# A change to a kernel

A Trainium2 kernel in raw Bass. Each change is traced through the code before it is run; then its result is given, and at the end why.

## The inputs

From the reference program:

~~~python
kernel_name = 'mk_cond_seq_d2_seqx_r4_3ef755'
~~~

The reference program's inputs, by name, type and shape:

~~~text
x: float32 [16, 256, 256]
itok_B_6_14: int32 [16]
itok_B_34_63: int32 [16]
fside_Bx16xSxS_0: float32 [16, 16, 256, 256]
mask_Bx1xSxS_bk0: bool [16, 1, 256, 256]
L0_cond_ln_g: float32 [256]
L0_cond_ln_b: float32 [256]
L0_cond_subj_emb: float32 [32, 64]
L0_cond_hyp_w1: float32 [64, 128]
L0_cond_hyp_b1: float32 [128]
L0_cond_hyp_w2: float32 [128, 128]
L0_cond_hyp_b2: float32 [128]
L0_cond_sty_w1: float32 [128, 64]
L0_cond_sty_b1: float32 [64]
L0_cond_sty_w2: float32 [64, 512]
L0_cond_sty_b2: float32 [512]
L0_cond_router_w: float32 [256, 8]
L0_cond_exp_w1: float32 [8, 256, 1024]
L0_cond_exp_b1: float32 [8, 1024]
L0_cond_exp_w2: float32 [8, 1024, 256]
L0_cond_exp_b2: float32 [8, 256]
L1_cond_W_ada: float32 [256, 512]
L1_cond_b_ada: float32 [512]
L1_cond_Wq: float32 [256, 256]
L1_cond_bq: float32 [256]
L1_cond_Wk: float32 [256, 256]
L1_cond_bk: float32 [256]
L1_cond_Wv: float32 [256, 256]
L1_cond_bv: float32 [256]
L1_cond_Wo: float32 [256, 256]
L1_cond_bo: float32 [256]
L1_cond_W1: float32 [256, 1024]
L1_cond_b1: float32 [1024]
L1_cond_W2: float32 [1024, 256]
L1_cond_b2: float32 [256]
L1_cond_g2: float32 [256]
L1_cond_beta2: float32 [256]
~~~

## The kernel

This version passes the check below. Parts that the changes do not touch are left out, as marked.

~~~python
from contextlib import ExitStack
import numpy as np
import concourse.bass as bass
from concourse import mybir
F32 = mybir.dt.float32
F32R = mybir.dt.float32r
I32 = mybir.dt.int32
U32 = mybir.dt.uint32
U8 = mybir.dt.uint8
ALU = mybir.AluOpType
ACT = mybir.ActivationFunctionType
X = mybir.AxisListType.X
P = 128
B, T, D = 16, 256, 256
J = T // P
C = D // P
E, FF = 8, 1024
F = FF // P
K = 2
H, HD = 16, 16
SUBJ, SE, SH = 32, 64, 128
REGION = B * T + P
TILES = (K * B * T - P) // P + E
# ... lines 24 to 28 left out
IDENT, BELOW, ONES, SLOT, TILE_NO, REGION_ROW, SPREAD, CONSTS = 0, 128, 256, 384, 392, 464, 472, 728
class Steps:
    def __init__(self, eng, sem, base=0):
        self.eng, self.sem, self.at = eng, sem, base
    def did(self, instruction):
        self.at = self.at + 1
        instruction.then_inc(self.sem, 1)
    def then(self, instruction):
        self.did(instruction)
        self.eng.wait_ge(self.sem, self.at)
    def then_alone(self, instruction):
        self.did(instruction)
        wait_alone(self.eng, self.sem, self.at)
def wait_alone(eng, sem, value):
    if isinstance(value, int):
        eng.wait_ge(sem, value)
    else:
        value = eng.to_reg(value)
        eng.wait_ge(sem, 1)
        eng.wait_ge(sem, value)
def wait_free(eng, sem, value, alone=False):
    if isinstance(value, int):
        if value > 0:
            eng.wait_ge(sem, value)
    elif alone:
        wait_alone(eng, sem, value)
    else:
        eng.wait_ge(sem, value)
def exists(n):
    return not isinstance(n, int) or 0 <= n < B
# ... lines 59 to 69 left out
def spread(ap, shape, at):
    return ap.unsqueeze(at).to_broadcast(shape)
def condition_and_route(nc, ctx, io, keep):
    sems = {}
    def sem(name):
        if name not in sems:
            sems[name] = ctx.enter_context(nc.semaphore(name))
        return sems[name]
    def sb(name, shape, dt=F32):
        return ctx.enter_context(nc.sbuf_tensor(name, shape, dt))
    def bank(name):
        return ctx.enter_context(nc.psum_tensor(name, [P, 512], F32))
# ... lines 82 to 85 left out
    slot8 = const[:, SLOT:SLOT + E]
    region_row = const[:, REGION_ROW:REGION_ROW + E]
    gates, out_row = keep["gates"], keep["out_row"]
# ... lines 89 to 92 left out
    xin = [sb(f"xin{i}", [P, J, D]) for i in range(2)]
    row_stats = sb("row_stats", [P, J, 6])
    row_mv = sb("row_mv", [P, J, 2])
    row_rstd = sb("row_rstd", [P, J])
    col_stats = sb("col_stats", [P, C, 6])
    col_mv = sb("col_mv", [P, C, 2])
    col_rstd = sb("col_rstd", [P, C])
    col_scale = sb("col_scale", [P, C])
    col_mean_s = sb("col_mean_s", [P, C])
    col_shift = sb("col_shift", [P, C])
    minus_half = sb("minus_half", [P, 2])
    gamma = sb("gamma", [P, C, B])
    beta = sb("beta", [P, C, B])
    columns = sb("columns", [P, 2, C * T])
    hT, h2T = [columns[:, i, :].rearrange("p (c t) -> p c t", c=C) for i in range(2)]
    token_rows = sb("token_rows", [P, 2, J * D])
    h2 = [token_rows[:, i, :].rearrange("p (j d) -> p j d", j=J) for i in range(2)]
    logits = sb("logits", [P, J, E])
    best = sb("best", [P, J, E])
    best_at = sb("best_at", [P, J, E], U32)
    gap = sb("gap", [P, J])
    gap_exp = sb("gap_exp", [P, J])
    gap_sum = sb("gap_sum", [P, J])
    chosen = sb("chosen", [P, K, J])
    onehot = sb("onehot", [P, K * J, E])
    picked = sb("picked", [P, J, E])
    count = sb("count", [P, E])
    rank_base = sb("rank_base", [P, J, E])
    count_mid = sb("count_mid", [P, E])
    rank_sel = sb("rank_sel", [P, K * J, E])
    row_f = sb("row_f", [P, K * J])
    row_i = [sb(f"row_i{i}", [P, K * J], U32) for i in range(2)]
    chosen_all = sb("chosen_all", [P, B, K * J])
    row_all = sb("row_all", [P, B, K * J])
# ... lines 127 to 135 left out
    htok = [xin[0][:, i, :] for i in range(2)]
    y = xin[1][:, 0, :]
# ... lines 138 to 149 left out
    ps_logit, ps_rank, ps_back = ps_th0, ps_th1, ps_y
# ... lines 151 to 156 left out
    def w1_piece(e, k):
        start = (k % C) * FF + (k // C) * 512
        return w1[:, bass.ds(e, 1), start:start + 512].rearrange("p e n -> p (e n)")
    def w2_piece(e, k):
        return w2[:, bass.ds(e, 1), k * 512:(k + 1) * 512].rearrange("p e n -> p (e n)")
    block = ctx.enter_context(nc.Block())
    @block.sync
    def _(sp):
        sp.dma_start(const[:], io["const"]).then_inc(consts_in, 16)
        sp.dma_start(vec[:], io["vec"]).then_inc(consts_in, 16)
        for i in range(2):
            sp.dma_start(xin[i][:], x_rows[i]).then_inc(sem(f"x_in{i}"), 16)
# ... lines 169 to 176 left out
        with sp.Fori(1, B // 2) as i:
            for par in range(2):
                wait_alone(sp, sem("xn_ready"), J * (2 * i + par - 1))
                sp.dma_start(xin[par][:], x_rows[bass.ds(2 * i + par, 1)].rearrange("b p j d -> p (b j) d")
                             ).then_inc(sem(f"x_in{par}"), 16)
        for par in range(2):
            sp.wait_ge(sem(f"row_sent{par}"), 16 * K * J * (B // 2))
        sp.wait_ge(sem("pad_sent"), 16 * E)
        sp.wait_ge(sem("tables_ready"), 1)
        def expert_of(t):
            return sp.value_load(tile_tab[0:1, 0, bass.ds(t, 1)], min_val=0, max_val=E - 1)
        def load(tile):
            wait_free(sp, sem("tile_turned"), tile.t - 1, alone=True)
            row = sp.value_load(tile_tab[0:1, 1, bass.ds(tile.t, 1)], min_val=0, max_val=E * REGION - P)
            sp.dma_start(htok[tile.par], dispatch[bass.ds(row, P), :]).then_inc(sem(f"tile_in{tile.par}"), 16)
        def load_b1(tile):
            wait_free(sp, sem("hid_ready"), 2 * (tile.t - 1), alone=True)
            row = io["b1"][bass.ds(expert_of(tile.t), 1), :].rearrange("e n -> (e n)")
            sp.dma_start(b1[tile.par][:], row.partition_broadcast(P)).then_inc(sem(f"b1_in{tile.par}"), 16)
        def load_b2(tile):
            wait_free(sp, sem("y_ready"), tile.t - 1, alone=True)
            row = io["b2"][bass.ds(expert_of(tile.t), 1), :].rearrange("e n -> (e n)")
            sp.dma_start(b2[tile.par][:], row.partition_broadcast(P)).then_inc(sem(f"b2_in{tile.par}"), 16)
        def store(t):
            sp.wait_ge(sem("y_ready"), t + 1)
            sp.dma_start(expert_out[bass.ds(t * P, P), :], y).then_inc(sem("y_sent"), 16)
# ... lines 203 to 215 left out
    def _(pool):
# ... lines 217 to 220 left out
        pool.indirect_dma_start(cond["emb"][0:B, :], None, io["subj_emb"],
                                bass.IndirectOffsetOnAxis(ap=cond["ids"][:, 0:1], axis=0),
                                bounds_check=SUBJ - 1, oob_is_err=False).then_inc(sem("emb_in"), 16)
        def row_rsqrt(b):
            pool.wait_ge(sem("row_var_ready"), b + 1)
            if not (isinstance(b, int) and b == 0):
                pool.wait_ge(sem("xn_ready"), J * b)
            pool.tensor_tensor(row_rstd[:], row_mv[:, :, 1], minus_half[:, 0:J], ALU.pow).then_inc(sem("row_rstd_ready"), 1)
        def col_rsqrt(b):
            pool.wait_ge(sem("col_var_ready"), b + 1)
            pool.tensor_tensor(col_rstd[:], col_mv[:, :, 1], minus_half[:, 0:C], ALU.pow).then_inc(sem("col_rstd_ready"), 1)
        def send_rows(b, par):
            wait_alone(pool, sem("row_i_ready"), b + 1)
            wait_alone(pool, sem("h2_ready"), b + 1)
            for k in range(K):
                for j in range(J):
                    q = k * J + j
                    pool.indirect_dma_start(dispatch, bass.IndirectOffsetOnAxis(ap=row_i[par][:, q:q + 1], axis=0),
                                            h2[par][:, j, :], None,
                                            bounds_check=E * REGION - 1, oob_is_err=False).then_inc(sem(f"row_sent{par}"), 16)
        def step(i, par, rows, cols, routed):
            b = 2 * i + par
            if rows:
                row_rsqrt(b)
            if cols:
                col_rsqrt(b - 1)
            if routed:
# ... lines 248 to 251 left out
        for e in range(E):
            pool.indirect_dma_start(dispatch, bass.IndirectOffsetOnAxis(ap=pad_i[:, e:e + 1], axis=0),
# ... lines 254 to 256 left out
        def body(tile):
            if a_tile(tile.t):
                e = pool.value_load(tile_tab[0:1, 0, bass.ds(tile.t, 1)], min_val=0, max_val=E - 1)
                for k in range(PARTS):
                    wait_alone(pool, sem("w2_upper"), PARTS * tile.t + k + 1)
                    pool.tensor_tensor(w2_part["lo"][:, k, :], w2_piece(e, k), w2_part["hi"][:, k, :].bitcast(F32),
                                       ALU.subtract).then_inc(sem("w2_split"), 1)
        tile_loop(pool, body)
    @block.scalar
    def _(act):
        cond_scalar(nc, act, cond, vec, sem)
        def load_experts(b):
            for dst, src in ((w1, io["w1"]), (w2, io["w2"])):
                dst, src = [ap.rearrange("p e (i n) -> p (e i) n", i=2)[:, bass.ds(b, 1), :] for ap in (dst[:], src)]
                act.dma_start(dst, src).then_inc(sem("w_in"), 16)
        def step(i, par, rows, cols, routed):
            b = 2 * i + par
            if rows:
                load_experts(b)
            if routed:
                act.wait_ge(sem("gap_ready"), b - 1)
                act.activation(gap_exp[:], gap[:], ACT.Exp).then_inc(sem("gap_exp_ready"), 1)
            if rows:
                act.wait_ge(sem("xnT_done"), b + 1)
                if not (isinstance(b, int) and b == 0):
                    act.wait_ge(sem("h2T_ready"), b)
                for c in range(C):
                    act.activation(hT[:, c, :], ps_t[:, c * T:(c + 1) * T], ACT.Identity, bias=vec[:, LN_B + c:LN_B + c + 1],
                                   scale=vec[:, LN_G + c:LN_G + c + 1]).then_inc(sem("hT_ready"), 1)
            if cols:
                p = 1 - par
                own = i if par else i - 1
                act.wait_ge(sem("back_done"), b)
                if not (isinstance(own, int) and own == 0):
                    act.wait_ge(sem(f"row_sent{p}"), 16 * K * J * own)
# ... lines 292 to 302 left out
        def upper_w1(t):
            e = act.value_load(tile_tab[0:1, 0, bass.ds(t, 1)], min_val=0, max_val=E - 1)
            for k in range(PARTS):
                wait_free(act, sem("w1_used"), PARTS * (t - 1) + k + 1, alone=True)
                act.activation(w1_part["hi"][:, k, :], w1_piece(e, k), ACT.Copy).then_inc(sem("w1_upper"), 1)
        def upper_w2(t):
            e = act.value_load(tile_tab[0:1, 0, bass.ds(t, 1)], min_val=0, max_val=E - 1)
            for k in range(PARTS):
                wait_free(act, sem("w2_used"), PARTS * (t - 1) + k + 1, alone=True)
# ... lines 312 to 325 left out
    def _(pe):
# ... lines 327 to 329 left out
        def step(i, par, rows, cols, routed):
            b = 2 * i + par
            if routed:
                pe.wait_ge(sem("picked_ready"), b - 1)
                pe.matmul(ps_rank[:, 0:J * E], below, picked[:].rearrange("p j e -> p (j e)"), start=True, stop=True)
                pe.matmul(ps_rank[:, J * E:2 * J * E], ones, picked[:].rearrange("p j e -> p (j e)"),
                          start=True, stop=True).then_inc(sem("rank_done"), 1)
            if rows:
                pe.wait_ge(sem("xn_ready"), J * (b + 1))
                if not (isinstance(b, int) and b == 0):
                    pe.wait_ge(sem("hT_ready"), C * b)
# ... lines 341 to 343 left out
                last.then_inc(sem("xnT_done"), 1)
            if cols:
                pe.wait_ge(sem("h2T_ready"), b)
                if not (isinstance(b, int) and b == 1):
                    pe.wait_ge(sem("logits_taken"), b - 1)
                for j in range(J):
                    for c in range(C):
                        last = pe.matmul(ps_logit[:, j * E:(j + 1) * E], h2T[:, c, j * P:(j + 1) * P], router[:, c, :],
                                         start=(c == 0), stop=(c == C - 1))
                last.then_inc(sem("logits_done"), 1)
                if not (isinstance(b, int) and b == 1):
                    pe.wait_ge(sem("h2_ready"), b - 1)
                for j in range(J):
                    for c in range(C):
                        last = pe.transpose(ps_back[:, j * D + c * P:j * D + (c + 1) * P], h2T[:, c, j * P:(j + 1) * P], ident)
                last.then_inc(sem("back_done"), 1)
        xin_n = keep["xn"]
        pipeline(pe, step)
        def turn_in(tile):
            t = tile.t
            pe.wait_ge(sem(f"tile_in{tile.par}"), 16 * (tile.before + 1))
            if isinstance(t, int) and t == 0:
                pe.wait_ge(sem("h2_ready"), B)
                pe.wait_ge(sem("hT_ready"), C * B)
            else:
                pe.wait_ge(sem("htokT_split"), t)
            for c in range(C):
                last = pe.transpose(ps_t[:, c * P:(c + 1) * P], htok[tile.par][:, c * P:(c + 1) * P], ident)
            last.then_inc(sem("tile_turned"), 1)
        def up(t):
            pe.wait_ge(sem("htokT_split"), t + 1)
            for k in range(PARTS):
                i, c = k // C, k % C
                pe.wait_ge(sem("w1_split"), PARTS * t + k + 1)
                if c == 0:
                    wait_free(pe, sem("hid_ready"), 2 * t + i - 1)
                for n, (a, b) in enumerate(PASSES):
                    last = pe.matmul(ps_h[i][:, :], htokT[a][:, c, :], w1_part[b][:, k, :],
                                     start=(c == 0 and n == 0), stop=(c == C - 1 and n == 2))
                last.then_inc(sem("w1_used"), 1)
        def turn_hidden(t):
            pe.wait_ge(sem("hid_ready"), 2 * (t + 1))
            wait_free(pe, sem("hidT_split"), 2 * t)
            for f in range(F):
                last = pe.transpose(ps_th[f // 4][:, (f % 4) * P:(f % 4 + 1) * P], hid[:, f * P:(f + 1) * P], ident)
            last.then_inc(sem("hid_turned"), 1)
        def down(t):
            pe.wait_ge(sem("hidT_split"), 2 * (t + 1))
            wait_free(pe, sem("y_ready"), t)
            for k in range(PARTS):
                pe.wait_ge(sem("w2_split"), PARTS * t + k + 1)
                for f in (2 * k, 2 * k + 1):
                    for n, (a, b) in enumerate(PASSES):
                        last = pe.matmul(ps_y[:, 0:D], hidT[a][:, f * P:(f + 1) * P], w2_part[b][:, k, (f % 2) * D:(f % 2 + 1) * D],
                                         start=(f == 0 and n == 0), stop=(f == F - 1 and n == 2))
                last.then_inc(sem("w2_used"), 1)
        def body(tile):
            t = tile.t
            if a_tile(t - 1):
                turn_hidden(t - 1)
            if a_tile(t):
                up(t)
            if a_tile(t + 1):
                turn_in(tile.ahead(1))
            if a_tile(t - 1):
                down(t - 1)
        tile_loop(pe, body)
    @block.vector
    def _(dve):
        xn = keep["xn"]
        dve.wait_ge(consts_in, consts_need)
# ... lines 415 to 512 stand in the diff
        s.then(dve.tensor_tensor(tiles_n[:], count[:], region_row, ALU.subtract))
        dve.tensor_copy(pad_i[:], pad_f[:]).then_inc(sem("pad_ready"), 1)
        s.then(dve.tensor_scalar(tiles_n[:], tiles_n[:], float(P - 1), 1.0 / P, ALU.add, ALU.mult))
        s.then(dve.tensor_scalar(tiles_n[:], tiles_n[:], -(P - 1) / (2.0 * P), MAGIC, ALU.add, ALU.add))
        s.then(dve.tensor_scalar(tiles_n[:], tiles_n[:], -MAGIC, None, ALU.add))
        s.then(dve.tensor_copy(tiles_cum[0][:], tiles_n[:]))
        now = 0
        for shift in (1, 2, 4):
            s.did(dve.tensor_copy(tiles_cum[1 - now][:, 0:shift], tiles_cum[now][:, 0:shift]))
            s.then(dve.tensor_tensor(tiles_cum[1 - now][:, shift:E], tiles_cum[now][:, shift:E], tiles_cum[now][:, 0:E - shift], ALU.add))
            now = 1 - now
        cum = tiles_cum[now]
        s.then(dve.tensor_tensor(delta[:], cum[:], tiles_n[:], ALU.subtract))
        s.then(dve.tensor_scalar(delta[:], delta[:], float(P), None, ALU.mult))
        s.then(dve.tensor_tensor(delta[:], delta[:], region_row, ALU.subtract))
        tile_no = const[0:1, TILE_NO:TILE_NO + TILES]
        s.then(dve.tensor_tensor(tiles, spread(tile_no, [1, TILES, E], 2), spread(cum[0:1, :], [1, TILES, E], 1), ALU.is_ge))
        s.then(dve.tensor_reduce(tile_e[:], tiles, X, ALU.add))
        s.then(dve.tensor_scalar(tile_e[:], tile_e[:], float(E - 1), None, ALU.min))
        s.then(dve.tensor_tensor(tiles, spread(tile_e[:], [1, TILES, E], 2), spread(slot8[0:1, :], [1, TILES, E], 1), ALU.is_equal))
        s.then(dve.tensor_tensor(tiles, tiles, spread(delta[0:1, :], [1, TILES, E], 1), ALU.mult))
        s.did(dve.tensor_reduce(tile_row[:], tiles, X, ALU.add))
        s.then(dve.tensor_scalar(tile_ok[:], tile_no, cum[0:1, E - 1:E], None, ALU.is_lt))
        s.then(dve.scalar_tensor_tensor(tile_row[:], tile_no, float(P), tile_row[:], ALU.mult, ALU.subtract))
        s.then(dve.tensor_tensor(tile_row[:], tile_row[:], tile_ok[:], ALU.mult))
        s.did(dve.tensor_copy(tile_tab[:, 0, :], tile_e[:]))
        dve.tensor_copy(tile_tab[:, 1, :], tile_row[:]).then_inc(sem("tables_ready"), 1)
        dve.wait_ge(sem("h2T_ready"), B)
        every = chosen_all[:].rearrange("p b q -> p (b q)")
        s.then(dve.tensor_tensor(big, spread(every, [P, B * K * J, E], 2), spread(slot8, [P, B * K * J, E], 1), ALU.is_equal))
        s.then(dve.tensor_tensor(big, big, spread(delta[:], [P, B * K * J, E], 1), ALU.mult))
        s.then(dve.tensor_reduce(every, big, X, ALU.add))
        s.then(dve.tensor_tensor(every, every, row_all[:].rearrange("p b q -> p (b q)"), ALU.add))
        s.did(dve.tensor_copy(out_row[:], chosen_all[:]))
        dve.wait_ge(sem("w_in"), 16 * 2 * B)
        dve.wait_ge(sem("tables_ready"), 1)
        def lower_hidden(t):
            for i in range(2):
                dve.wait_ge(sem("hidT_upper"), 2 * t + i + 1)
                cols = slice(i * 512, (i + 1) * 512)
                dve.scalar_tensor_tensor(hidT["lo"][:, cols], ps_th[i][:, :], 0.0, hidT["hi"][:, cols].bitcast(F32),
                                         ALU.max, ALU.subtract).then_inc(sem("hidT_split"), 1)
        def take_hidden(tile, i):
            t = tile.t
            dve.wait_ge(sem("w1_used"), PARTS * t + C * (i + 1))
            if i == 0:
# ... lines 559 to 562 left out
        def lower_w1(t, e, k):
            wait_alone(dve, sem("w1_upper"), PARTS * t + k + 1)
            dve.tensor_tensor(w1_part["lo"][:, k, :], w1_piece(e, k), w1_part["hi"][:, k, :].bitcast(F32),
                              ALU.subtract).then_inc(sem("w1_split"), 1)
        def lower_tokens(t):
            dve.wait_ge(sem("htokT_upper"), t + 1)
            dve.tensor_tensor(htokT["lo"][:], ps_t[:, 0:C * P].rearrange("p (c m) -> p c m", c=C), htokT["hi"][:].bitcast(F32),
                              ALU.subtract).then_inc(sem("htokT_split"), 1)
# ... lines 571 to 576 left out
        def body(tile):
            t = tile.t
            if a_tile(t + 1):
                e = dve.value_load(tile_tab[0:1, 0, bass.ds(t + 1, 1)], min_val=0, max_val=E - 1)
# ... lines 581 to 603 left out
        self.par = offset % 2
        self.before = UNROLL // 2 * round_ + offset // 2
    def ahead(self, n):
        return Tile(self.round, self.offset + n)
def a_tile(t):
    return not isinstance(t, int) or 0 <= t < TILES
# ... lines 610 to 653 left out
        last = pe.matmul(ps_a[:, m * B:(m + 1) * B], w["sty_w2"][:, m * P:(m + 1) * P], w["a3"][:, :], start=True, stop=True)
# ... lines 655 to 661 left out
def cond_scalar(nc, act, w, vec, sem):
# ... lines 663 to 669 left out
    act.activation(w["half"][:], w["turns"][:], ACT.Tanh, scale=0.5).then_inc(sem("tanh_ready"), 1)
def cond_vector(nc, dve, w, vec, ps_a, ps_b, gamma, beta, keep, sem):
    s = Steps(dve, sem("cond_step"))
    dve.wait_ge(sem("cond_in"), 16 * 6)
    s.then(dve.tensor_copy(w["t"][:], w["t_int"][:]))
    s.then(dve.tensor_scalar(w["q"][:], w["t"][:], 0.01, None, ALU.mult))
    s.then(dve.tensor_scalar(w["qh"][:], w["q"][:], 4097.0, None, ALU.mult))
    s.then(dve.tensor_tensor(w["r"][:], w["qh"][:], w["q"][:], ALU.subtract))
    s.then(dve.tensor_tensor(w["qh"][:], w["qh"][:], w["r"][:], ALU.subtract))
    s.then(dve.tensor_tensor(w["ql"][:], w["q"][:], w["qh"][:], ALU.subtract))
    s.then(dve.scalar_tensor_tensor(w["r"][:], w["qh"][:], -100.0, w["t"][:], ALU.mult, ALU.add))
    s.then(dve.scalar_tensor_tensor(w["r"][:], w["ql"][:], -100.0, w["r"][:], ALU.mult, ALU.add))
    s.then(dve.scalar_tensor_tensor(w["q"][:], w["r"][:], 0.01, w["q"][:], ALU.mult, ALU.add))
    s.then(dve.tensor_scalar(w["q"][:], w["q"][:], 4000.0, None, ALU.mult))
    for i in range(2):
        last = dve.tensor_scalar(w["angle"][:, i, :], w["q"][:], vec[:, FREQ:FREQ + 1], None, ALU.mult)
    s.then(last)
    for i in range(2):
        last = dve.tensor_scalar(w["turns"][:, i, :], w["angle"][:, i, :], 1.0 / (2 * np.pi), 0.25 * i, ALU.mult, ALU.add)
# ... lines 689 to 691 left out
    for part in two_pi:
        s.then(dve.scalar_tensor_tensor(w["angle"][:], w["turns"][:], -part, w["angle"][:], ALU.mult, ALU.add))
# ... lines 694 to 704 left out
    for c in range(C):
        dve.tensor_scalar(w["pre"][:, c, :], ps_a[:, c * B:(c + 1) * B], vec[:, STY_B2 + c:STY_B2 + c + 1], None, ALU.add)
        last = dve.tensor_scalar(beta[:, c, :], ps_a[:, (C + c) * B:(C + c + 1) * B], vec[:, STY_B2 + C + c:STY_B2 + C + c + 1], None, ALU.add)
    s.then(last)
    s.then(dve.tensor_scalar(w["neg"][:], w["pre"][:], -1.0, None, ALU.mult))
    dve.tensor_tensor(w["low"][:], w["pre"][:], w["neg"][:], ALU.min).then_inc(sem("low_ready"), 1)
    dve.wait_ge(sem("soft_log_ready"), 1)
    s.then(dve.scalar_tensor_tensor(gamma[:], w["pre"][:], 0.0, w["log"][:], ALU.max, ALU.add))
    s.then(dve.tensor_scalar(gamma[:], gamma[:], 1e-8, None, ALU.add))
    dve.wait_ge(sem("tanh_ready"), 1)
    s.then(dve.tensor_scalar(w["half"][:], w["half"][:], 1.0, 0.5, ALU.add, ALU.mult))
    dve.tensor_tensor(w["wave"][:], w["half"][:], w["turns"][:], ALU.mult).then_inc(sem("wave_ready"), 1)
    dve.wait_ge(sem("cond_product"), 6)
    for c in range(C):
        dve.tensor_scalar(keep["scale"][:, c, :], ps_b[:, c * B:(c + 1) * B], vec[:, ADA_B + c:ADA_B + c + 1], 1.0, ALU.add, ALU.add)
        last = dve.tensor_scalar(keep["shift"][:, c, :], ps_b[:, (C + c) * B:(C + c + 1) * B],
                                 vec[:, ADA_B + C + c:ADA_B + C + c + 1], None, ALU.add)
# ... lines 722 to 727 left out
def transformer(nc, ctx, io, keep):
    sems = {}
    def sem(name):
        if name not in sems:
            sems[name] = ctx.enter_context(nc.semaphore(name))
        return sems[name]
    def sb(name, shape, dt=F32):
        return ctx.enter_context(nc.sbuf_tensor(name, shape, dt))
    def bank(name):
        return ctx.enter_context(nc.psum_tensor(name, [P, 512], F32))
    const, vec, gates, out_row = keep["const"], keep["vec"], keep["gates"], keep["out_row"]
    scale, shift, xn = keep["scale"], keep["shift"], keep["xn"]
# ... lines 740 to 751 left out
    row_now = sb("row_now", [P, K * J], U32)
    gate_now = sb("gate_now", [P, K * J])
    mod_now = sb("mod_now", [P, 2, C])
    x = sb("x", [P, J, D])
    picked_rows = sb("picked_rows", [P, K * J, D])
# ... lines 757 to 781 left out
    hT = h_rows[:]
# ... lines 783 to 797 left out
    def _(sp):
        def load_x(n):
            wait_free(sp, sem("src_read"), n, alone=True)
            sp.dma_start(x[:], x_rows[bass.ds(n, 1)].rearrange("b p j d -> p (b j) d")).then_inc(sem("x2_in"), 16)
        def load_mask(n):
            wait_free(sp, sem("mask_taken"), n, alone=True)
            sp.dma_start(mask[:], mask_rows[bass.ds(n, 1)].rearrange("b p j k -> p (b j) k")).then_inc(sem("mask_in"), 16)
        def load_bias(n, c):
            wait_free(sp, sem("neg_ready"), J * (H * n + CHUNK * (c - RING + 1)), alone=True)
            sp.dma_start(bias[:, c % RING, :, :].rearrange("p h (j k) -> p h j k", j=J),
                         bias_rows[bass.ds(n, 1), :, c * CHUNK:(c + 1) * CHUNK].rearrange("b p h j k -> p (b h) j k")
                         ).then_inc(sem(f"bias_in{c % RING}"), 16)
        def send_parts(n):
            wait_free(sp, sem("stack_in"), 16 * 16 * n, alone=True)
# ... lines 812 to 816 left out
        def bring_stacks(n, par):
# ... lines 818 to 820 left out
            for which, dst, order in (("q", q_stack[par], ("hi", "lo", "hi", "lo")), ("k", k_stack[par], ("hi", "hi", "lo", "lo"))):
                for term, piece in enumerate(order):
                    rows = io[f"{which}_{piece}"].rearrange("(s i d) t -> i d s t", i=2, d=HD)
                    for i in range(2):
                        at = i * 64 + term * HD
                        sp.dma_start(dst[at:at + HD, :, :], rows[i]).then_inc(sem("stack_in"), 16)
        def step(n, par):
            starting = isinstance(n, int) and n < 0
# ... lines 829 to 833 left out
            if exists(n - 2):
                sp.wait_ge(sem("result_ready"), n - 1)
                sp.dma_start(out_rows[bass.ds(n - 2, 1)].rearrange("b p j d -> p (b j) d"), result[:]).then_inc(sem("out_sent"), 16)
# ... lines 837 to 854 left out
    def _(pool):
# ... lines 856 to 860 left out
        def gather(n):
            wait_free(pool, sem("src_read"), n)
            wait_free(pool, sem("xmT_ready"), C * n)
            pool.tensor_copy(gate_now[:], gates[:, bass.ds(n, 1), :, :].rearrange("p b k j -> p (b k j)")).then_inc(sem("entry_cols"), 1)
            pool.tensor_copy(mod_now[:, 0, :], scale[:, :, bass.ds(n, 1)].rearrange("p c b -> p (c b)")).then_inc(sem("entry_cols"), 1)
            pool.tensor_copy(mod_now[:, 1, :], shift[:, :, bass.ds(n, 1)].rearrange("p c b -> p (c b)")).then_inc(sem("entry_cols"), 1)
            pool.tensor_copy(row_now[:], out_row[:, bass.ds(n, 1), :].rearrange("p b q -> p (b q)")).then_inc(sem("entry_cols"), 1)
            wait_alone(pool, sem("entry_cols"), 4 * (n + 1))
            for q in range(K * J):
                pool.indirect_dma_start(picked_rows[:, q, :], None, io["expert_out"],
                                        bass.IndirectOffsetOnAxis(ap=row_now[:, q:q + 1], axis=0),
                                        bounds_check=TILES * P - 1, oob_is_err=False).then_inc(sem("rows_in"), 16)
        def add_mask(n, c):
            wait_alone(pool, sem(f"bias_in{c % RING}"), 16 * (2 * n + c // RING + 1))
            pool.wait_ge(sem("mask_taken"), n + 1)
            pool.tensor_tensor(bias[:, c % RING, :, :], bias[:, c % RING, :, :],
                               spread(mask_f[:].rearrange("p j k -> p (j k)"), [P, CHUNK, J * T], 1), ALU.add
                               ).then_inc(sem("bias_masked"), 1)
        def lower_gelu(n, pair):
            wait_alone(pool, sem("act_upper"), 4 * n + pair + 1)
            at = 2 * pair % 4
            pool.tensor_tensor(act_part["lo"][:, 2 * pair:2 * pair + 2, :], up_f[:, at:at + 2, :],
                               act_part["hi"][:, 2 * pair:2 * pair + 2, :].bitcast(F32), ALU.subtract).then_inc(sem("act_split"), 1)
        def take_mask(n):
            wait_alone(pool, sem("mask_in"), 16 * (n + 1))
            wait_free(pool, sem("bias_masked"), PIECES * n, alone=True)
            pool.tensor_scalar(mask_f[:], mask[:].bitcast(U8), MASKED, None, ALU.mult).then_inc(sem("mask_taken"), 1)
        def step(n, par):
            starting = isinstance(n, int) and n < 0
# ... lines 890 to 922 left out
    def _(act):
        for dst, name in ((wq, "wq"), (wk, "wk"), (wv, "wv")):
            act.dma_start(dst[:], io[name]).then_inc(sem("qkv_in"), 16)
        act.dma_start(bv[:], io["rows"][0].partition_broadcast(P)).then_inc(sem("qkv_in"), 16)
        act.wait_ge(sem("rows_in"), 16 * K * J)
        for i, dst in enumerate((bo, b2)):
            act.dma_start(dst[:], io["rows"][1 + i].partition_broadcast(P)).then_inc(sem("layer_in"), 16)
# ... lines 930 to 934 left out
        def exponentials(n, h, par):
            act.wait_ge(sem("neg_ready"), J * (H * n + h + 1))
            wait_free(act, sem("p_turned"), H * n + h - 1)
            for j in range(J):
                act.activation(prob[h % 2][:, j, :], neg[h % 2][:, j, :], ACT.Exp, scale=-1.0,
# ... lines 940 to 944 left out
        def modulate(n, par):
# ... lines 946 to 948 left out
            for c in range(C):
                act.activation(xmT[par][:, c, :], ps_g[1][:, c * T:(c + 1) * T], ACT.Identity, bias=mod_now[:, 1, c:c + 1],
                               scale=mod_now[:, 0, c:c + 1]).then_inc(sem("xmT_ready"), 1)
# ... lines 952 to 961 left out
        def take_hT(n):
            act.wait_ge(sem("h_turned"), n + 1)
            wait_free(act, sem("hT_split"), n)
            for c in range(C):
                act.activation(hT[:, c, :], ps_g[1][:, c * T:(c + 1) * T], ACT.Identity, bias=vec[:, LN2_B + c:LN2_B + c + 1],
                               scale=vec[:, LN2_G + c:LN2_G + c + 1]).then_inc(sem("hT2_ready"), 1)
        def tanh(n, pair):
            act.wait_ge(sem("ff1_done"), 4 * n + pair + 1)
            wait_free(act, sem("gelu_ready"), 4 * n + pair - 1)
            for i in range(2):
                f = 2 * pair + i
                act.activation(tanh_f[:, f % 4, :], ps_g[1 - pair % 2][:, i * T:(i + 1) * T], ACT.Tanh, bias=tanh_b[:, f:f + 1],
                               scale=0.851).then_inc(sem("tanh2_ready"), 1)
        def upper_gelu(n, pair):
            act.wait_ge(sem("gelu_ready"), 4 * n + pair + 1)
            wait_free(act, sem("ff2_done"), n)
            at = 2 * pair % 4
            act.activation(act_part["hi"][:, 2 * pair:2 * pair + 2, :], up_f[:, at:at + 2, :], ACT.Copy).then_inc(sem("act_upper"), 1)
        def step(n, par):
            for h in range(H):
# ... lines 982 to 990 left out
                if isinstance(n, int) and n == 0 and h == 8:
# ... lines 992 to 1009 left out
    def _(pe):
        def scores(n, h, par):
            if h == 0:
                wait_alone(pe, sem("stack_in"), 256 * (n + 1))
            wait_free(pe, sem("neg_ready"), J * (H * n + h - 1), alone=True)
            rows = slice((h % 2) * 64, (h % 2) * 64 + 64)
            for j in range(J):
                last = pe.matmul(ps_s[h % 2][:, j * T:(j + 1) * T], q_stack[par][rows, h // 2, j * P:(j + 1) * P].bitcast(F32R),
                                 k_stack[par][rows, h // 2, :].bitcast(F32R), start=True, stop=True)
# ... lines 1019 to 1050 left out
        def spread_inv(n):
            wait_alone(pe, sem("invT_ready"), n + 1)
            wait_free(pe, sem("result_ready"), n, alone=True)
# ... lines 1054 to 1057 left out
        def turn_x(n):
            pe.wait_ge(sem("xn2_ready"), J * (n + 1))
            wait_free(pe, sem("invT_ready"), n - 1)
            for c in range(C):
                for j in range(J):
                    last = pe.transpose(ps_g[1][:, c * T + j * P:c * T + (j + 1) * P], xn[:, j, c * P:(c + 1) * P], ident)
# ... lines 1064 to 1123 left out
        def step(n, par):
            for h in range(H):
# ... lines 1126 to 1130 left out
                if isinstance(n, int) and n == 1 and h == 0:
# ... lines 1132 to 1161 left out
    def _(dve):
        def chain(name, count, n):
            return Steps(dve, sem(name), count * n)
        def combine_first(n):
            wait_free(dve, sem("xn2_ready"), J * n)
            dve.wait_ge(sem("x2_in"), 16 * (n + 1))
            dve.wait_ge(sem("rows_in"), 16 * K * J * (n + 1))
            dve.wait_ge(sem("entry_cols"), 4 * (n + 1))
            for j in range(J):
                last = dve.scalar_tensor_tensor(src[:, j, :], picked_rows[:, j, :], gate_now[:, j:j + 1], x[:, j, :], ALU.mult, ALU.add)
# ... lines 1172 to 1188 left out
        def normalise(n):
            dve.wait_ge(sem("rstd_ready"), n + 1)
            for j in range(J):
                dve.tensor_scalar(xn[:, j, :], src[:, j, :], mv[:, j, 0:1], rstd[:, j:j + 1],
                                  ALU.subtract, ALU.mult).then_inc(sem("xn2_ready"), 1)
        def minimum(n, h, par):
# ... lines 1195 to 1197 left out
            wait_free(dve, sem("p_ready"), J * (H * n + h - 1), alone=True)
# ... lines 1199 to 1217 left out
        def scale_ctx(n):
# ... lines 1219 to 1221 left out
            dve.tensor_tensor(ctxT[:], ctx_raw[:], halves(ps_g[0][:, :]), ALU.mult).then_inc(sem("ctxT_ready"), 1)
        def lower(n, which, g, shift_by):
            dve.wait_ge(sem(f"{which}_split"), C * (2 * n + 1))
            for m in range(C):
                dve.scalar_tensor_tensor(part[f"{which}_lo"][:, m, :], ps_g[g][:, m * T:(m + 1) * T], shift_by[:, m:m + 1],
                                         part[f"{which}_hi"][:, m, :].bitcast(F32), ALU.add, ALU.subtract).then_inc(sem(f"{which}_split"), 1)
# ... lines 1228 to 1235 left out
        def residual(n):
            dve.wait_ge(sem("wo_done"), n + 1)
            wait_free(dve, sem("h_rows_ready"), J * n)
            dve.tensor_tensor(x3[:], halves(ps_g[0][:, :]), spread(bo[:], [P, J, D], 1), ALU.add).then_inc(sem("x3_ready"), 1)
        def moments(n):
# ... lines 1241 to 1245 left out
            wait_free(dve, sem("rstd2_ready"), n, alone=True)
# ... lines 1247 to 1250 left out
        def prepare_sum(n):
            wait_free(dve, sem("out_sent"), 16 * n)
            dve.tensor_tensor(x3b[:], x3[:], spread(b2[:], [P, J, D], 1), ALU.add).then_inc(sem("x3b_ready"), 1)
        def normalise2(n):
            dve.wait_ge(sem("rstd2_ready"), n + 1)
            wait_free(dve, sem("hT_split"), n)
            for j in range(J):
                dve.tensor_scalar(h_rows[:, j, :], x3[:, j, :], mv2[:, j, 0:1], rstd2[:, j:j + 1],
                                  ALU.subtract, ALU.mult).then_inc(sem("h_rows_ready"), 1)
        def split_hT(n):
            dve.wait_ge(sem("hT2_ready"), C * (n + 1))
            wait_free(dve, sem("ff1_done"), 4 * n)
            dve.tensor_copy(hT_part["hi"][:], hT).then_inc(sem("hT_upper"), 1)
            dve.wait_ge(sem("hT_upper"), n + 1)
            dve.tensor_tensor(hT_part["lo"][:], hT, hT_part["hi"][:].bitcast(F32), ALU.subtract).then_inc(sem("hT_split"), 1)
        def gelu(n, pair):
# ... lines 1267 to 1273 left out
            at = 2 * pair % 4
            dve.scalar_tensor_tensor(up_f[:, at:at + 2, :], tanh_f[:, at:at + 2, :], 1.0, up_f[:, at:at + 2, :],
                                     ALU.add, ALU.mult).then_inc(sem("gelu_ready"), 1)
# ... lines 1277 to 1280 left out
        def prepare_attention():
# ... lines 1282 to 1284 left out
            dve.tensor_scalar(tanh_b[:], vec[:, FF_B1:FF_B1 + F], 0.851, None, ALU.mult).then_inc(sem("setup_done"), 1)
        def prepare_rest():
# ... lines 1287 to 1289 left out
            for i in range(4):
                dve.tensor_scalar(w2["hi"][:, 2 * i:2 * i + 2, :].rearrange("p f d -> p (f d)"), w2_raw[i], 0.5, None,
                                  ALU.mult).then_inc(sem("w_upper"), 1)
# ... lines 1293 to 1356 left out
def layers(nc, io):
    with ExitStack() as ctx:
        keep = {
            "const": ctx.enter_context(nc.sbuf_tensor("const", [P, CONSTS], F32)),
            "vec": ctx.enter_context(nc.sbuf_tensor("vec", [P, VECS], F32)),
            "gates": ctx.enter_context(nc.sbuf_tensor("gates", [P, B, K, J], F32)),
            "out_row": ctx.enter_context(nc.sbuf_tensor("out_row", [P, B, K * J], U32)),
            "scale": ctx.enter_context(nc.sbuf_tensor("scale", [P, C, B], F32)),
            "shift": ctx.enter_context(nc.sbuf_tensor("shift", [P, C, B], F32)),
            "xn": ctx.enter_context(nc.sbuf_tensor("xn", [P, J, D], F32)),
            "consts_in": ctx.enter_context(nc.semaphore("consts_in")),
        }
        io["dispatch"] = nc.dram_tensor("dispatch", (E * REGION, D), F32, kind="Internal").ap()
        io["expert_out"] = nc.dram_tensor("expert_out", (TILES * P, D), F32, kind="Internal").ap()
        for name in ("q_hi", "q_lo", "k_hi", "k_lo"):
            io[name] = nc.dram_tensor(name + "_rows", (D, T), F32, kind="Internal").ap()
# ... lines 1373 to 1376 left out
def kernel(**inputs):
# ... lines 1378 to 1380 left out
    def first(name):
        return given["L0_cond_" + name]
    def second(name):
# ... lines 1384 to 1419 left out
    io = {k: nc.dram_tensor(k + "_dram", v.shape, mybir.dt.from_np(v.dtype), kind="ExternalInput").ap() for k, v in arrays.items()}
    io["out"] = nc.dram_tensor("out_dram", (B * T, D), F32, kind="ExternalOutput").ap()
# ... lines 1422 to 1424 left out
~~~

## The check

Each version is built for the chip and then run in the instruction-level simulator with its race detector on. The run must end, and the outputs must be finite and agree with the reference within bounds. A version can fail by a data race, a semaphore race, a deadlock, NaN or inf, wrong values, a read of memory that it has not written, or a refusal by the build. The simulator fills memory that was never written with NaN and refuses most reads of bytes that still belong to an earlier tile.

## Change 1, to the kernel above

~~~diff
--- before.py
+++ after.py
@@ -415,98 +415,118 @@
         cond_vector(nc, dve, cond, vec, ps_h0, ps_h1, gamma, beta, keep, sem)
         dve.tensor_copy(count[:], region_row).then_inc(sem("count_ready"), 1)
         dve.wait_ge(sem("count_ready"), 1)
-        def row_moments(b, i, par):
-            dve.wait_ge(sem(f"x_in{par}"), 16 * (i + 1))
-            for j in range(J):
-                last = dve.bn_stats(row_stats[:, j, :], xin[par][:, j, :])
-            last.then_inc(sem("row_stats_done"), 1)
-            wait_free(dve, sem("row_rstd_ready"), b, alone=True)
-            wait_alone(dve, sem("row_stats_done"), b + 1)
-            for j in range(J):
-                last = dve.bn_aggr(row_mv[:, j, :], row_stats[:, j, :])
-            last.then_inc(sem("row_mv_done"), 1)
-            dve.wait_ge(sem("row_mv_done"), b + 1)
-            dve.tensor_scalar(row_mv[:, :, 1], row_mv[:, :, 1], 1e-5, None, ALU.add).then_inc(sem("row_var_ready"), 1)
-        def normalise_rows(b, par):
-            dve.wait_ge(sem("row_rstd_ready"), b + 1)
-            if not (isinstance(b, int) and b == 0):
-                dve.wait_ge(sem("xnT_done"), b)
-            for j in range(J):
-                dve.tensor_scalar(xn[:, j, :], xin[par][:, j, :], row_mv[:, j, 0:1], row_rstd[:, j:j + 1],
-                                  ALU.subtract, ALU.mult).then_inc(sem("xn_ready"), 1)
-        def column_moments(b):
-            dve.wait_ge(sem("hT_ready"), C * (b + 1))
-            for c in range(C):
-                last = dve.bn_stats(col_stats[:, c, :], hT[:, c, :])
-            last.then_inc(sem("col_stats_done"), 1)
-            wait_alone(dve, sem("col_stats_done"), b + 1)
-            for c in range(C):
-                last = dve.bn_aggr(col_mv[:, c, :], col_stats[:, c, :])
-            last.then_inc(sem("col_mv_done"), 1)
-            dve.wait_ge(sem("col_mv_done"), b + 1)
-            dve.tensor_scalar(col_mv[:, :, 1], col_mv[:, :, 1], 1e-8, None, ALU.add).then_inc(sem("col_var_ready"), 1)
-        def modulate_columns(b):
-            dve.wait_ge(sem("col_rstd_ready"), b + 1)
-            s = Steps(dve, sem("col_step"), 3 * b)
-            s.then(dve.tensor_tensor(col_scale[:], col_rstd[:], gamma[:, :, bass.ds(b, 1)].rearrange("p c b -> p (c b)"), ALU.mult))
-            s.then(dve.tensor_tensor(col_mean_s[:], col_mv[:, :, 0], col_scale[:], ALU.mult))
-            s.then(dve.tensor_tensor(col_shift[:], beta[:, :, bass.ds(b, 1)].rearrange("p c b -> p (c b)"), col_mean_s[:], ALU.subtract))
-            if not (isinstance(b, int) and b == 0):
-                dve.wait_ge(sem("back_done"), b)
-            for c in range(C):
-                last = dve.tensor_scalar(h2T[:, c, :], hT[:, c, :], col_scale[:, c:c + 1], col_shift[:, c:c + 1], ALU.mult, ALU.add)
-            last.then_inc(sem("h2T_ready"), 1)
-        ROUTE_STEPS = 16
-        def route(b, own, par):
-            s = Steps(dve, sem("route_step"), ROUTE_STEPS * b)
-            dve.wait_ge(sem("logits_done"), b + 1)
-            dve.tensor_copy(logits[:], ps_logit[:, 0:J * E].rearrange("p (j e) -> p j e", j=J)).then_inc(sem("logits_taken"), 1)
-            wait_alone(dve, sem("logits_taken"), b + 1)
-            for j in range(J):
-                last = dve.max(best[:, j, :], logits[:, j, :])
-            s.then_alone(last)
-            for j in range(J):
-                last = dve.max_index(best_at[:, j, :], best[:, j, :], logits[:, j, :])
-            s.did(last)
-            dve.tensor_tensor(gap[:], best[:, :, 1], best[:, :, 0], ALU.subtract).then_inc(sem("gap_ready"), 1)
-            dve.wait_ge(sem("route_step"), s.at)
-            s.then(dve.tensor_copy(chosen[:], best_at[:, :, 0:K].rearrange("p j k -> p k j")))
-            choice = chosen[:].rearrange("p k j -> p (k j)")
-            s.then(dve.tensor_tensor(onehot[:], spread(choice, [P, K * J, E], 2), spread(slot8, [P, K * J, E], 1), ALU.is_equal))
-            dve.tensor_tensor(picked[:], onehot[:, 0:J, :], onehot[:, J:2 * J, :], ALU.add).then_inc(sem("picked_ready"), 1)
-            s.did(dve.tensor_copy(chosen_all[:, bass.ds(b, 1), :].rearrange("p b q -> p (b q)"), choice))
-            dve.wait_ge(sem("gap_exp_ready"), b + 1)
-            s.then(dve.tensor_scalar(gap_sum[:], gap_exp[:], 1.0, None, ALU.add))
-            first = gates[:, bass.ds(b, 1), 0, :].rearrange("p b j -> p (b j)")
-            second = gates[:, bass.ds(b, 1), 1, :].rearrange("p b j -> p (b j)")
-            s.then(dve.reciprocal(gap_sum[:], gap_sum[:]))
-            s.did(dve.tensor_tensor(second, gap_exp[:], gap_sum[:], ALU.mult))
-            s.did(dve.tensor_copy(first, gap_sum[:]))
-            dve.wait_ge(sem("rank_done"), b + 1)
-            n = J * E
-            s.did(dve.tensor_tensor(rank_base[:, 0, :], ps_rank[:, 0:E], count[:], ALU.add))
-            s.then(dve.tensor_tensor(count_mid[:], ps_rank[:, n:n + E], count[:], ALU.add))
-            s.did(dve.tensor_tensor(rank_base[:, 1, :], ps_rank[:, E:2 * E], count_mid[:], ALU.add))
-            s.then(dve.tensor_tensor(count[:], ps_rank[:, n + E:n + 2 * E], count_mid[:], ALU.add))
-            s.then(dve.tensor_tensor(rank_sel[:].rearrange("p (k j) e -> p k j e", k=K), onehot[:].rearrange("p (k j) e -> p k j e", k=K),
-                                     spread(rank_base[:], [P, K, J, E], 1), ALU.mult))
-            s.then(dve.tensor_reduce(row_f[:], rank_sel[:], X, ALU.add))
-            s.did(dve.tensor_copy(row_all[:, bass.ds(b, 1), :].rearrange("p b q -> p (b q)"), row_f[:]))
-            if not (isinstance(own, int) and own == 0):
-                dve.wait_ge(sem(f"row_sent{par}"), 16 * K * J * own)
-            dve.tensor_copy(row_i[par][:], row_f[:]).then_inc(sem("row_i_ready"), 1)
+        ROUTE_STEPS = 15
         def step(i, par, rows, cols, routed):
             b = 2 * i + par
+            n = J * E
+            route = Steps(dve, sem("route_step"), ROUTE_STEPS * (b - 2))
+            scale = Steps(dve, sem("col_step"), 3 * (b - 1))
+            choice = chosen[:].rearrange("p k j -> p (k j)")
+            if cols:
+                dve.wait_ge(sem("hT_ready"), C * b)
+                for c in range(C):
+                    last = dve.bn_stats(col_stats[:, c, :], hT[:, c, :])
+                last.then_inc(sem("col_stats_done"), 1)
+            if routed:
+                dve.wait_ge(sem("logits_done"), b - 1)
+                dve.tensor_copy(logits[:], ps_logit[:, 0:n].rearrange("p (j e) -> p j e", j=J)).then_inc(sem("logits_taken"), 1)
+            if cols:
+                wait_alone(dve, sem("col_stats_done"), b)
+                for c in range(C):
+                    last = dve.bn_aggr(col_mv[:, c, :], col_stats[:, c, :])
+                last.then_inc(sem("col_mv_done"), 1)
+            if routed:
+                wait_alone(dve, sem("logits_taken"), b - 1)
+                for j in range(J):
+                    last = dve.max(best[:, j, :], logits[:, j, :])
+                route.did(last)
+            if cols:
+                dve.wait_ge(sem("col_mv_done"), b)
+                dve.tensor_scalar(col_mv[:, :, 1], col_mv[:, :, 1], 1e-8, None, ALU.add).then_inc(sem("col_var_ready"), 1)
+            if routed:
+                wait_alone(dve, sem("route_step"), route.at)
+                for j in range(J):
+                    last = dve.max_index(best_at[:, j, :], best[:, j, :], logits[:, j, :])
+                route.did(last)
+                dve.tensor_tensor(gap[:], best[:, :, 1], best[:, :, 0], ALU.subtract).then_inc(sem("gap_ready"), 1)
             if rows:
-                row_moments(b, i, par)
+                dve.wait_ge(sem(f"x_in{par}"), 16 * (i + 1))
+                dve.bn_stats(row_stats[:, 0, :], xin[par][:, 0, :])
+            if routed:
+                dve.wait_ge(sem("route_step"), route.at)
+                route.did(dve.tensor_copy(chosen[:], best_at[:, :, 0:K].rearrange("p j k -> p k j")))
+            if rows:
+                dve.bn_stats(row_stats[:, 1, :], xin[par][:, 1, :]).then_inc(sem("row_stats_done"), 1)
+            if routed:
+                dve.wait_ge(sem("route_step"), route.at)
+                route.did(dve.tensor_tensor(onehot[:], spread(choice, [P, K * J, E], 2), spread(slot8, [P, K * J, E], 1), ALU.is_equal))
+            if rows:
+                wait_free(dve, sem("row_rstd_ready"), b, alone=True)
+                wait_alone(dve, sem("row_stats_done"), b + 1)
+                for j in range(J):
+                    last = dve.bn_aggr(row_mv[:, j, :], row_stats[:, j, :])
+                last.then_inc(sem("row_mv_done"), 1)
+            if routed:
+                dve.wait_ge(sem("route_step"), route.at)
+                dve.tensor_tensor(picked[:], onehot[:, 0:J, :], onehot[:, J:2 * J, :], ALU.add).then_inc(sem("picked_ready"), 1)
+            if rows:
+                dve.wait_ge(sem("row_mv_done"), b + 1)
+                dve.tensor_scalar(row_mv[:, :, 1], row_mv[:, :, 1], 1e-5, None, ALU.add).then_inc(sem("row_var_ready"), 1)
             if cols:
-                column_moments(b - 1)
+                dve.wait_ge(sem("col_rstd_ready"), b)
+                scale.did(dve.tensor_tensor(col_scale[:], col_rstd[:], gamma[:, :, bass.ds(b - 1, 1)].rearrange("p c b -> p (c b)"), ALU.mult))
             if routed:
-                route(b - 2, i - 1, par)
+                route.did(dve.tensor_copy(chosen_all[:, bass.ds(b - 2, 1), :].rearrange("p b q -> p (b q)"), choice))
+                dve.wait_ge(sem("gap_exp_ready"), b - 1)
+                route.did(dve.tensor_scalar(gap_sum[:], gap_exp[:], 1.0, None, ALU.add))
+            if cols:
+                dve.wait_ge(sem("col_step"), scale.at)
+                scale.did(dve.tensor_tensor(col_mean_s[:], col_mv[:, :, 0], col_scale[:], ALU.mult))
+            if routed:
+                dve.wait_ge(sem("route_step"), route.at)
+                route.did(dve.reciprocal(gap_sum[:], gap_sum[:]))
+                summed = route.at
+                dve.wait_ge(sem("rank_done"), b - 1)
+                route.did(dve.tensor_tensor(rank_base[:, 0, :], ps_rank[:, 0:E], count[:], ALU.add))
+                route.did(dve.tensor_tensor(count_mid[:], ps_rank[:, n:n + E], count[:], ALU.add))
+            if cols:
+                dve.wait_ge(sem("col_step"), scale.at)
+                scale.did(dve.tensor_tensor(col_shift[:], beta[:, :, bass.ds(b - 1, 1)].rearrange("p c b -> p (c b)"), col_mean_s[:], ALU.subtract))
+            if routed:
+                dve.wait_ge(sem("route_step"), summed)
+                first = gates[:, bass.ds(b - 2, 1), 0, :].rearrange("p b j -> p (b j)")
+                second = gates[:, bass.ds(b - 2, 1), 1, :].rearrange("p b j -> p (b j)")
+                dve.tensor_tensor(second, gap_exp[:], gap_sum[:], ALU.mult).then_inc(sem("gates_ready"), 1)
+                dve.wait_ge(sem("route_step"), route.at)
+                route.did(dve.tensor_tensor(rank_base[:, 1, :], ps_rank[:, E:2 * E], count_mid[:], ALU.add))
+                dve.tensor_tensor(count[:], ps_rank[:, n + E:n + 2 * E], count_mid[:], ALU.add).then_inc(sem("count_ready"), 1)
+            if cols:
+                dve.wait_ge(sem("col_step"), scale.at)
+                wait_free(dve, sem("back_done"), b - 1)
+                for c in range(C):
+                    last = dve.tensor_scalar(h2T[:, c, :], hT[:, c, :], col_scale[:, c:c + 1], col_shift[:, c:c + 1], ALU.mult, ALU.add)
+                last.then_inc(sem("h2T_ready"), 1)
+            if routed:
+                dve.wait_ge(sem("route_step"), route.at)
+                route.did(dve.tensor_tensor(rank_sel[:].rearrange("p (k j) e -> p k j e", k=K), onehot[:].rearrange("p (k j) e -> p k j e", k=K),
+                                            spread(rank_base[:], [P, K, J, E], 1), ALU.mult))
+                dve.tensor_copy(first, gap_sum[:]).then_inc(sem("gates_ready"), 1)
             if rows:
-                normalise_rows(b, par)
-            if cols:
-                modulate_columns(b - 1)
+                dve.wait_ge(sem("row_rstd_ready"), b + 1)
+                wait_free(dve, sem("xnT_done"), b)
+                dve.tensor_scalar(xn[:, 0, :], xin[par][:, 0, :], row_mv[:, 0, 0:1], row_rstd[:, 0:1],
+                                  ALU.subtract, ALU.mult).then_inc(sem("xn_ready"), 1)
+            if routed:
+                dve.wait_ge(sem("route_step"), route.at)
+                route.did(dve.tensor_reduce(row_f[:], rank_sel[:], X, ALU.add))
+            if rows:
+                dve.tensor_scalar(xn[:, 1, :], xin[par][:, 1, :], row_mv[:, 1, 0:1], row_rstd[:, 1:2],
+                                  ALU.subtract, ALU.mult).then_inc(sem("xn_ready"), 1)
+            if routed:
+                dve.wait_ge(sem("route_step"), route.at)
+                wait_free(dve, sem(f"row_sent{par}"), 16 * K * J * (i - 1))
+                dve.tensor_copy(row_i[par][:], row_f[:]).then_inc(sem("row_i_ready"), 1)
+                route.did(dve.tensor_copy(row_all[:, bass.ds(b - 2, 1), :].rearrange("p b q -> p (b q)"), row_f[:]))
         pipeline(dve, step)
         s = Steps(dve, sem("table_step"))
         s.did(dve.tensor_scalar(pad_f[:], count[:], vec[:, PART:PART + 1], None, ALU.add))
~~~

### Trace

1. The hunk list, in order.
 - `row_moments`, `normalise_rows`, `column_moments`, `modulate_columns` and `route` are removed. Their bodies are interleaved in one `step`.
 - `ROUTE_STEPS` goes from 16 to 15. Two `Steps` objects are built per step: `route`, based at `ROUTE_STEPS * (b - 2)` on `route_step`, and `scale`, based at `3 * (b - 1)` on `col_step`.
 - Column part: `col_stats`, `col_mv`, `col_scale`, `col_mean_s`, `col_shift`, `h2T`; semaphores `col_stats_done`, `col_mv_done`, `col_var_ready`, `h2T_ready`.
 - Row part: `row_stats`, `row_mv`, `xn`; semaphores `row_stats_done`, `row_mv_done`, `row_var_ready`, `xn_ready`.
 - Route part: `logits`, `best`, `best_at`, `gap`, `chosen`, `onehot`, `picked`, `gap_sum`, `gates`, `rank_base`, `count_mid`, `count`, `rank_sel`, `row_f`, `row_i`, `chosen_all`, `row_all`. The two gate writes move to a new semaphore `gates_ready`, and the `count` write moves to `count_ready`.

2. Index translation. The old calls were `column_moments(b - 1)`, `modulate_columns(b - 1)` and `route(b - 2, i - 1, par)`. The old wait `hT_ready >= C * ((b-1) + 1)` becomes `C * b`. `logits_done >= (b-2)+1` becomes `b - 1`. `back_done >= b - 1`, `gap_exp_ready >= b - 1`, `rank_done >= b - 1` and `row_sent{par} >= 16*K*J*(i-1)` all match. `wait_free` skips a Python integer of 0 or less, which covers the old special case for 0. These translations are right.

3. Row part, first trip b = 0: only rows. `x_in0 >= 16`; `bn_stats` of j = 0, then of j = 1 with the increment; `row_stats_done >= 1`; `bn_aggr` twice; `row_mv_done >= 1`; the add of 1e-5 gives `row_var_ready` 1. Pool answers with `row_rstd_ready` 1, and both `xn` writes follow. Could the j = 0 `bn_stats`, which has no increment, be unfinished at the wait? The Trainium skill page on PSUM gives the VectorE queue as strict FIFO, and the code rests on a later instruction's completion in the same way for the `last` of each j loop. Nothing here differs from the earlier dependence.

4. Cross-engine order at b = 1, columns added. `hT_ready >= 2` comes from the scalar engine's b = 0 step. `col_mv_done` reaches 1, then `col_var_ready` 1. Pool runs `row_rsqrt(1)` before `col_rsqrt(0)`, so it needs `row_var_ready >= 2` first. The Vector stream produces that before its own `col_rstd_ready` wait. `col_step` climbs 1, 2, 3 from base 0, through `col_scale`, `col_mean_s`, `col_shift`. The next base is 3, so `scale` agrees with its constant. `h2T_ready` becomes 1. No cycle.

5. First routed trip, b = 2, base 0. PE's `logits_done` is 1 from its b = 1 step after `h2T_ready >= 1`. `picked_ready` 1 is raised before the Vector wait on `rank_done >= 1`, and `gap_ready` 1 before the wait on `gap_exp_ready >= 1`. The `row_var_ready` 3 increment precedes the `col_rstd_ready >= 2` wait, so Pool is not blocked. This trip runs through.

6. Is data ordered within that trip? `rank_base[:, 1, :]` waits `route.at`, which is `count_mid`'s increment. `second` waits `summed`, the reciprocal. `rank_sel` waits `rank_base[:, 1, :]`. `row_i` waits `row_f`. `first` reads `gap_sum` after `summed` was met. The next trip's `count` read follows waits on the completions of `rank_sel` and `row_f`, later in the same queue. No unordered access appears.

7. Count the `route.did` calls in the routed trip against the constant.
 - 1 `max`, 2 `max_index`, 3 `chosen`, 4 `onehot`, 5 `chosen_all`, 6 `gap_sum` add, 7 `reciprocal`.
 - 8 `rank_base[:, 0, :]`, 9 `count_mid`, 10 `rank_base[:, 1, :]`, 11 `rank_sel`, 12 `row_f`, 13 `row_all`.
 The gate writes go to `gates_ready` and `count` goes to `count_ready`, so they do not count. The total is 13, and the constant is 15.

8. Check the counting method on the old code: `max`, `max_index`, `chosen`, `onehot`, `chosen_all`, `gap_sum`, `reciprocal`, `second`, `first`, `rank_base` 0, `count_mid`, `rank_base` 1, `count`, `rank_sel`, `row_f`, `row_all`: 16, equal to the old constant. So the Vector stream alone filled `route_step`, and no unseen line added to it. Three increments left the chain (`second`, `first`, `count`), while the constant fell by one.

9. Second routed trip, b = 3. Base is `15 * (3 - 2)` = 15, while `route_step` stands at 13. The two `max` instructions issue, and `route.did(last)` sets `route.at` to 16 and raises the semaphore to 14. After the `col_var_ready` add comes `wait_alone(dve, sem("route_step"), route.at)`, which needs 16. Could a later increment supply the missing two? The remaining increments are all behind this wait on the same queue, so no.
 If b is a register value, `wait_alone` first waits for 1, which is met, then for 16, which is not. The result is the same.

10. What the others do then: Pool's `row_rsqrt(3)` waits `row_var_ready >= 4`, whose add lies behind the stuck wait. PE waits `picked_ready >= 2`, the scalar engine waits `gap_ready >= 2`, and SP waits on `xn_ready`. All of these come from the Vector stream. Every engine stops.

11. Remaining places. `count_ready` also carries the initial copy's increment, but its only printed wait, for 1, is passed before the loop. `gates_ready` has no printed wait inside the loop; later readers of `gates` sit far behind and are never reached. The body of `pipeline` is left out, but any schedule with rows, cols and routed over B = 16 batches makes a second routed trip.

12. Weighing: the printed lines show no race or illegal operand ahead of b = 3. The mismatch 13 against 15 is certain on every schedule and is met at the second routed trip. The forecast is a hang on `route_step`, at 14 with 16 required.

Verdict before the run: it deadlocks (chance of passing: 2 in 100).

### Result

The version deadlocked.

~~~text
DeadlockException: Deadlock detected!
simulate(): machine quiescent with 21 timeline(s) still parked — deadlock:
  core 0 I-12534: parked on SemWait { wait: SyncWait { sync_type: semaphore, id: 106, ant_name: Some("xn_ready"), wait_mode: sem_ge_reg, wait_value: None, wait_reg: Some("SP_tmp_82") }, receive_overhead_ns: 0 }
  core 0 I-1462: parked on SemWait { wait: SyncWait { sync_type: semaphore, id: 144, ant_name: Some("gap_ready"), wait_mode: sem_ge_imm, wait_value: Some(2), wait_reg: None }, receive_overhead_ns: 8 }
  core 0 I-2692: parked on SemWait { wait: SyncWait { sync_type: semaphore, id: 156, ant_name: Some("picked_ready"), wait_mode: sem_ge_imm, wait_value: Some(2), wait_reg: None }, receive_overhead_ns: 29 }
  core 0 I-3779: parked on SemWait { wait: SyncWait { sync_type: semaphore, id: 164, ant_name: Some("route_step"), wait_mode: sem_ge_imm, wait_value: Some(16), wait_reg: None }, receive_overhead_ns: 7 }
[cut]
~~~

## Trying a fix

Steps 7 and 9 found this: a routed trip gives 13 counted increments against `ROUTE_STEPS = 15`, so the second trip parks on `route_step` for 16. The parked waits on `gap_ready`, `picked_ready` and `xn_ready` follow, as step 10 says. The stride must be 13.

~~~diff
--- before.py
+++ after.py
@@ -416,5 +416,5 @@
         dve.tensor_copy(count[:], region_row).then_inc(sem("count_ready"), 1)
         dve.wait_ge(sem("count_ready"), 1)
-        ROUTE_STEPS = 15
+        ROUTE_STEPS = 13
         def step(i, par, rows, cols, routed):
             b = 2 * i + par
~~~

With a stride of 13 each routed trip starts at the value that `route_step` holds, and its first wait needs 14 in the second trip. The `col_step` stride of 3 already agrees. The remaining risk is a race on `count` or `gates`, whose writes left the chain, but later Vector completions are waited for before `count` is read again. Left-out lines of `pipeline` keep a small doubt. Chance of passing: 90 in 100.

The patched version passed the check.

The run confirms that the stride of 13 cures the fault: all routed trips end, and the check reports no race and no wrong value (simulator only, not run on a chip). The patch adds no wait and gives up nothing of the interleaving. The pass also settles the forecast's doubt over `count`, `gates` and the left-out `pipeline` for this check. The `col_step` stride of 3 needs no mending.

## Why change 1 failed

The base that a trip's `Steps` object starts from must equal the number of increments that the earlier trips issue on its semaphore, or its waits do not count what they are meant to count. The rule comes from the code: `did` advances `at` by one for each increment, and `ROUTE_STEPS * (b - 2)` assumes the same number in every trip. Before the change the 16 counted increments matched the constant 16. A chip would hang too: the Trainium skill's page on debugging hangs lists an unsatisfiable semaphore wait as a usual cause (not run).

The trace in hindsight. The forecast of a deadlock was right, down to the semaphore and the count required. Steps 7, 8 and 9 decide it and hold: the recount, the same count tried on the old code, and the first wait of the second routed trip. The printed part of the message bears out step 10's waits on `picked_ready`, `gap_ready` and `xn_ready`; Pool's wait on `row_var_ready` is not in the printed part. Steps 3 and 6 leaned on queue order and steps 5 and 11 on lines left out; the patched version's pass settles their doubts for the simulator only. That the unprinted body of `pipeline` reaches a second routed trip is confirmed by the deadlock itself.

To carry over. When a rewrite adds or removes increments of a per-trip step semaphore, or moves them to other semaphores, recount the increments of one trip and compare them with the constant that sets the next trip's base.
